# A change to a kernel

A Trainium2 kernel in raw Bass. Each change is traced through the code before it is run; then its result is given, and at the end why.

## The inputs

From the reference program:

~~~python
kernel_name = 'mk_adaln_attn_ffn_d2_seqx_r8_dee0a3'
~~~

The reference program's inputs, by name, type and shape:

~~~text
x: float32 [32, 32, 512]
cond_512: float32 [32, 64]
L0_cond_weights: float32 [4, 32, 32, 3]
L0_cond_biases: float32 [4, 32]
L0_cond_mod_w: float32 [4, 32, 64]
L0_cond_mod_b: float32 [4, 32]
L0_attn_Wqkv: float32 [6144, 512]
L0_attn_Wo: float32 [512, 4096]
L0_cond2_weights: float32 [4, 32, 32, 3]
L0_cond2_biases: float32 [4, 32]
L0_cond2_mod_w: float32 [4, 32, 64]
L0_cond2_mod_b: float32 [4, 32]
L0_ffn_weight: float32 [512, 512]
L0_ffn_lora_A: float32 [8, 512, 16]
L0_ffn_lora_B: float32 [8, 16, 512]
L0_ffn_gw1: float32 [32, 512]
L0_ffn_gb1: float32 [32]
L0_ffn_ln_gamma: float32 [32]
L0_ffn_ln_beta: float32 [32]
L0_ffn_gw2: float32 [8, 32]
L0_ffn_gb2: float32 [8]
L1_cond_weights: float32 [4, 32, 32, 3]
L1_cond_biases: float32 [4, 32]
L1_cond_mod_w: float32 [4, 32, 64]
L1_cond_mod_b: float32 [4, 32]
L1_attn_wq_a: float32 [128, 512]
L1_attn_q_a_ln_w: float32 [128]
L1_attn_wq_b: float32 [4096, 128]
L1_attn_wkv_a: float32 [96, 512]
L1_attn_kv_a_ln_w: float32 [32]
L1_attn_wkv_b: float32 [6144, 32]
L1_attn_wo: float32 [512, 4096]
L1_cond2_weights: float32 [4, 32, 32, 3]
L1_cond2_biases: float32 [4, 32]
L1_cond2_mod_w: float32 [4, 32, 64]
L1_cond2_mod_b: float32 [4, 32]
L1_ffn_W_base: float32 [512, 512]
L1_ffn_b_base: float32 [512]
L1_ffn_W_router: float32 [8, 512]
L1_ffn_A: float32 [8, 16, 512]
L1_ffn_B: float32 [8, 512, 16]
~~~

## The kernel

This version passes the check below. Parts that the changes do not touch are left out, as marked.

~~~python
import math
from contextlib import ExitStack
import numpy as np
# ... lines 4 to 9 stand in the diff
B, C, L = 32, 32, 512
P = 128
R = P // C
T = L // R
G = 4
NGROUP = B // G
TOK = B * C
NTILE = TOK // P
HALF = 512
NHALF = TOK // HALF
NET, LAYER, TAPS = 4, 4, 3
# ... lines 21 to 23 left out
HD, NH, NKV = 128, 32, 8
GQ = NH // NKV
# ... lines 26 to 43 left out
FFN_BANK = (4, 5, 6, 7, 0, 1, 2, 3)
# ... lines 45 to 69 left out
    return np.repeat(np.eye(R, dtype=np.float32), C, 0)
# ... lines 71 to 73 left out
NE, RANK, TOPK = 8, 16, 2
NGATE = 32
# ... lines 76 to 106 left out
        self.eng, self.sem, self.n = eng, sem, 0
# ... lines 108 to 112 left out
    def link(self, ins):
        self.mark(ins)
        self.wait()
# ... lines 116 to 123 stand in the diff
        stream = sb("stream", [P, B, T])
        xt = sb("xt", [P, R, TOK])
        wblk = sb("wblk", [P, NET, NBLKS, C])
        ident = sb("ident", [P, P])
# ... lines 128 to 131 left out
        cbias = sb("cbias", [P, NET, LAYER])
        NACT = 2 * G * (T + 2)
        acts = sb("acts", [P, 6 * NACT])
        act0, act1 = (acts[:, n * NACT:(n + 1) * NACT].rearrange("p (a g t) -> p a g t", a=2, g=G) for n in range(2))
# ... lines 136 to 147 stand in the diff
                self.at = 0
            def take(self, *shape, parts=P):
                n = int(np.prod(shape))
                v = arena[0:parts, self.at:self.at + n]
                self.at += n
                assert self.at <= ARENA, self.at
                if len(shape) == 1:
# ... lines 155 to 167 stand in the diff
        f1_in = sp0.take(R, NAT1)
        f1_out = sp0.take(R, P)
        f1_bias = sp0.take(1, R)
        sp1 = Spare()
        sp1.at = sp0.at
# ... lines 173 to 177 left out
        sp2.at = sp0.at
        late = sp2.take(4, TOK)
        sp3 = Spare()
        sp3.at = sp0.at
# ... lines 182 to 188 stand in the diff
        conv = Region()
        act4 = conv.take(2, G, T)
        setup = Region()
        setup.at = 2048
        wrep = setup.take(NET * LAYER, TAPS, C)
        factor = setup.take(TAPS, NBLKS)
        tmpw = setup.take(2, 12 * C)
# ... lines 196 to 203 left out
        dval = setup.take(NET * LAYER, B)
        att0 = Region()
        rot = att0.take(2, 2, HALF)
        qk = att0.take(1 + GQ, TOK)
# ... lines 208 to 214 stand in the diff
        nat = ffn.take(NTILE, NAT0)
        gate_a = ffn.take(NTILE, NGATE)
        gate_b = ffn.take(NTILE, NGATE)
        gate_p = ffn.take(NTILE, NE, NGATE)
# ... lines 219 to 234 left out
        rms = att1.take(4, NTILE)
        probs1 = att1.take(2, 16, C)
# ... lines 237 to 242 stand in the diff
        wo1 = att1b.take(2, GQ, R * P)
        probs1_t = fresh[:, :, :, :].rearrange("p b r c -> p (b r c)").rearrange(
            "p (a g j q) -> p a g j q", a=NTILE, g=GQ, j=G)
        made = fresh[:, :, :, :].rearrange("p b r c -> p (b r c)")
# ... lines 247 to 253 left out
        s_stream = [sem(f"stream_pair{i}_loaded") for i in range(NGROUP // 2)]
        s_const = sem("constants_made")
# ... lines 256 to 260 left out
        s_wblk = [sem(f"net{n}_conv_blocks_ready") for n in range(NET)]
# ... lines 262 to 267 left out
        s_turn = sem("conv_output_turned")
        s_xt = [sem(f"tokens_ready{p}") for p in range(2)]
# ... lines 270 to 278 stand in the diff
        s_score = sem("l0_scores_done")
        s_pull = sem("scores_turned")
# ... lines 281 to 283 left out
        s_exp = sem("exponentials_ready")
        s_recip = sem("row_sums_inverted")
# ... lines 286 to 292 stand in the diff
        s_nat = [sem(f"ffn{n}_token_products_done") for n in range(2)]
        s_natc = [sem(f"ffn{n}_token_products_copied") for n in range(2)]
# ... lines 295 to 306 left out
        s1_wo = [sem(f"l1_wo{p}_loaded") for p in range(2)]
# ... lines 308 to 330 left out
        s_back = [sem(f"stage{n}_turned_back") for n in range(4)]
        s_added = [sem(f"stage{n}_stream_updated") for n in range(4)]
        nets = [int(s[1]) for s in stages if s[0] == "c"]
        SOFT0 = 2 * NKV if "a0" in stages else 0
        def done(net, per):
            return nets.index(net) * per
# ... lines 337 to 344 stand in the diff
            for layer in range(LAYER):
                n, b = NBLK[layer], BLK0[layer]
                acc = wblk[:, net, b:b + n, :]
                t = tmp[:, 0:n * C].rearrange("p (n c) -> p n c", c=C)
                for k in range(TAPS):
                    w = wrep[:, net * LAYER + layer, k, :].unsqueeze(1).broadcast_to([P, n, C])
                    f = factor[:, k, b:b + n].unsqueeze(2).broadcast_to([P, n, C])
                    ch.link(eng.tensor_tensor(acc if k == 0 else t, w, f, ALU.mult))
                    if k:
                        last = eng.tensor_tensor(acc, acc, t, ALU.add)
                        if k < TAPS - 1:
                            ch.link(last)
                if layer < LAYER - 1:
                    ch.link(last)
            last.then_inc(s_wblk[net], 1)
        @block.sync
        def _(sp):
# ... lines 362 to 370 left out
            for i in range(NGROUP // 2):
                pair = slice(2 * i * G, 2 * (i + 1) * G)
                sp.dma_start(stream[:, pair, :], a["x"][:, pair, :]).then_inc(s_stream[i], 16)
            sp.dma_start(rope0[:, :, :], a["rope0"]).then_inc(s_const_loaded, 16)
# ... lines 375 to 392 stand in the diff
                sp.dma_start(f0_out, a["f0_out"]).then_inc(s_fw[0], 16)
                sp.dma_start(f0_rows[:, 0, :], a["f0_rows"]).then_inc(s_fw[0], 16)
            if "f1" in stages:
                sp.dma_start(f1_in, a["f1_in"]).then_inc(s_fw[1], 16)
                sp.dma_start(f1_out, a["f1_out"]).then_inc(s_fw[1], 16)
# ... lines 398 to 404 stand in the diff
                    sp.wait_ge(s_fdve[0], 4)
                sp.dma_start(a1_in, a["a1_in"]).then_inc(s1_w, 16)
# ... lines 407 to 412 left out
                if "f0" in stages:
                    sp.wait_ge(s_back[1], NGROUP)
# ... lines 415 to 420 left out
            if dump == "final":
                for i in range(NGROUP // 2):
                    pair = slice(2 * i * G, 2 * (i + 1) * G)
                    sp.wait_ge(s_added[3], 2 * i + 2)
                    sp.dma_start(out[:, pair, :], stream[:, pair, :]).then_inc(s_out, 16)
                sp.wait_ge(s_out, 16 * (NGROUP // 2))
            if dump == "stream":
                sp.wait_ge(s_added[nets[-1]], NGROUP)
                sp.dma_start(out, stream[:, :, :].rearrange("p b t -> p (b t)")).then_inc(s_out, 16)
                sp.wait_ge(s_out, 16)
            if dump == "xt":
                for p in range(2):
                    sp.wait_ge(s_xt[p], done(nets[-1], 4) + NGROUP // 2)
                sp.dma_start(out, xt[:, :, :].rearrange("p r n -> p (r n)")).then_inc(s_out, 16)
# ... lines 435 to 437 left out
        def _(pe):
# ... lines 439 to 446 left out
            def blk(net, layer, first, count=4):
                b = BLK0[layer] + first
# ... lines 449 to 456 stand in the diff
                    pe.wait_ge(s_in, done(net, 8) + g + 1)
                    x = act0[:, p]
# ... lines 459 to 463 left out
                for i in range(NGROUP // 2):
                    for p in range(2):
                        g = 2 * i + p
                        pe.wait_ge((s_eva, s_evd)[p][0], done(net, 4) + i + 1)
# ... lines 468 to 475 left out
                    for p in range(2):
                        g = 2 * i + p
                        pe.wait_ge(s_evd[1], done(net, 8) + g + 1)
# ... lines 479 to 487 left out
                    for p in range(2):
                        g = 2 * i + p
                        pe.wait_ge(s_eva[2], done(net, 8) + g + 1)
                        pe.wait_ge(s_evd[2], done(net, 8) + g + 1)
# ... lines 492 to 498 left out
                    for p in range(2):
                        g = 2 * i + p
                        pe.wait_ge((s_eva, s_evd)[p][3], done(net, 4) + i + 1)
                        if i:
                            pe.wait_ge(s_xt[p], done(net, 4) + i)
                        for j in range(G):
                            last = pe.transpose(ps[:, TURN[p], j * P:(j + 1) * P], act4[:, p, j, :], ident[:, :])
                        last.then_inc(s_turn, 1)
# ... lines 507 to 534 stand in the diff
                        if i:
                            pe.wait_ge(s_pull, 2 * (i - 1) + t + 1)
                        for m in range(4):
                            for j in range(G):
                                b = (4 * t + m) * G + j
                                last = pe.matmul(ps[32 * j:32 * j + 32, 3 + t, m * P:(m + 1) * P],
# ... lines 541 to 581 stand in the diff
                for p in range(2):
                    pe.wait_ge(s_xt[p], done(2 * n + 1, 4) + NGROUP // 2)
                pe.wait_ge(s_fw[n], 64)
# ... lines 585 to 591 left out
                def main(k):
                    half, r_out = k // 4, k % 4
# ... lines 594 to 596 left out
                def lora(k):
                    half, r_out = k // 4, k % 4
# ... lines 599 to 621 left out
            def attention1():
                for p in range(2):
                    pe.wait_ge(s_xt[p], done(2, 4) + NGROUP // 2)
                pe.wait_ge(s1_w, 80)
                pe.wait_ge(s1_wm, 48)
                def project(m):
                    o = ps[:, m // 2, (m % 2) * 256:(m % 2) * 256 + QA + QK1]
                    for r in range(R):
                        last = pe.matmul(o, xt[:, r, m * P:(m + 1) * P], a1_in[:, r, :],
                                         start=(r == 0), stop=(r == R - 1))
                    if m % 2:
                        last.then_inc(s1_nat, 1)
# ... lines 634 to 664 left out
                def queries(i, tiles):
                    for k in tiles:
                        if k >= 4 or i:
                            pe.wait_ge(s1_rot, 8 * i + k - 3)
                        g, half = k // 2, k % 2
# ... lines 670 to 683 left out
                def pv(i):
                    for half in range(2):
                        pe.wait_ge(s1_place, 2 * i + half + 1)
                        if i:
                            pe.wait_ge(s1_head, 2 * i + half - 1)
                        for m in range(4):
                            q = 4 * half + m
                            for g in range(GQ):
                                last = pe.matmul(ps[32 * g:32 * g + 32, 5 + half, m * P:(m + 1) * P],
                                                 values1[:, q, :], probs1_t[:, q, g, :, :].rearrange("k j q -> k (j q)"),
                                                 start=True, stop=True)
                        last.then_inc(s1_pv, 1)
# ... lines 696 to 713 left out
                for n in range(8):
                    half, r_out = n // 4, n % 4
# ... lines 716 to 719 left out
            def turn_back(stage, ready):
                for what, count in ready:
                    pe.wait_ge(what, count)
                for g in range(NGROUP):
# ... lines 724 to 728 left out
                    last.then_inc(s_back[stage], 1)
# ... lines 730 to 745 left out
        def _(act):
# ... lines 747 to 749 left out
            act.wait_ge(s_const, 2)
            act.activation(dval[:, :, :], ps[:, 1, :].rearrange("p (n b) -> p n b", b=B), ACT.Sqrt,
                           bias=eps[:, 0:1], scale=CONV_SCALE ** 2).then_inc(s_sqrt, 1)
            def conv_stack(net):
                if net == nets[0]:
                    act.wait_ge(s_scales, 1)
                for i in range(NGROUP // 2):
                    for layer, p in CONV_STEPS:
# ... lines 758 to 762 left out
                        dst = [act1[:, p], act2[:, p, 0], act3[:, p, 0], act4[:, p]][layer]
                        off = 0 if layer == 3 else 1
                        act.wait_ge(s_conv[layer], done(net, 16) + 2 * g + 1 if wide else done(net, 8) + g + 1)
                        for j in range(G):
                            b = g * G + j
                            bias = cbias[:, net, 3:4] if layer == 3 else mid_bias[:, net, layer, b:b + 1]
                            last = act.activation(dst[:, j, off:off + T], bank[:, j * T:(j + 1) * T],
                                                  ACT.Identity, bias=bias, scale=mid_scale[:, net, layer, b:b + 1])
# ... lines 771 to 800 stand in the diff
                    act.wait_ge(s_nat[n], q + 1)
                    act.activation(nat[:, 2 * q:2 * q + 2, 0:width],
                                   ps[:, q, :].rearrange("p (a b) -> p a b", a=2)[:, :, 0:width],
                                   ACT.Copy).then_inc(s_natc[n], 1)
# ... lines 805 to 816 left out
                for k in range(0, 8, 2):
                    half, r_out = k // 4, k % 4
# ... lines 819 to 823 left out
            def attention1():
                def copy_projection(q):
                    act.wait_ge(s1_nat, q + 1)
                    act.activation(nat1[:, 2 * q:2 * q + 2, :],
                                   ps[:, q, :].rearrange("p (a b) -> p a b", a=2)[:, :, 0:QA + QK1],
                                   ACT.Copy).then_inc(s1_natc, 1)
                def copy_query_weights(q):
                    act.wait_ge(s1_wq, q + 1)
                    act.activation(wq1[:, 16 * q:16 * q + 16, ROT:QK1],
                                   ps[:, 4 + q, :].rearrange("p (h l) -> p h l", l=LAT), ACT.Copy).then_inc(s1_wqc, 1)
# ... lines 834 to 875 left out
                for k in range(0, 8, 2):
                    half, r_out = k // 4, k % 4
# ... lines 878 to 893 left out
        def _(dve):
# ... lines 895 to 899 left out
            def zero_pads():
                rows_of = acts[:, :].rearrange("p (n t) -> p n t", t=T + 2)
                dve.memset(rows_of[:, :, 0:1], 0.0)
                dve.memset(rows_of[:, :, T + 1:T + 2], 0.0).then_inc(s_const, 1)
# ... lines 904 to 923 left out
            for k in range(3):
                src = s4 if k == 1 else d4
# ... lines 926 to 932 left out
            def conv_stack(net):
                for i in range(NGROUP // 2):
                    for layer, p in CONV_STEPS:
# ... lines 936 to 940 left out
                        dst = [act1[:, p], act2[:, p, 1], act3[:, p, 1], act4[:, p]][layer]
                        off = 0 if layer == 3 else 1
                        dve.wait_ge(s_conv[layer], done(net, 16) + 2 * g + 2 if wide else done(net, 8) + g + 1)
# ... lines 944 to 948 left out
                        if layer == 1:
# ... lines 950 to 953 left out
                            dve.wait_ge(s_eva[layer], done(net, 8) + g + 1)
                            end = act2[0:32, p, 0, :, 1]
                            last = dve.tensor_tensor(end, end, edge[0:32, net, samples], ALU.add)
# ... lines 957 to 963 stand in the diff
                    dve.transpose(probs[:, t, :, :].rearrange("p a b -> p (a b)"), ps[:, 3 + t, :])\
# ... lines 965 to 984 left out
            def attention0():
                cos = rope0[:, 0, :]
                sin = rope0[:, 1, :]
                def rotate(i, k):
                    dve.wait_ge(s_qkv, 12 * i + k + 1)
                    n = 10 * i + k
                    if n >= 2:
                        dve.wait_ge(s_rope, n - 1)
                    x = ps[:, k % 3, :].rearrange("p (b s) -> p b s", s=C)
                    y = rot[:, k % 2, :, :].rearrange("p a (b s) -> p a b s", s=C)
                    dve.tensor_tensor(y[:, 0], x, cos.unsqueeze(1).broadcast_to([P, HALF // C, C]), ALU.mult)
                    for h in range(2):
                        src, dst = slice(64 * h, 64 * h + 64), slice(64 - 64 * h, 128 - 64 * h)
# ... lines 998 to 1005 stand in the diff
                        if i + 1 < NKV:
# ... lines 1007 to 1009 left out
                        if k == 3:
# ... lines 1011 to 1022 stand in the diff
                    x = stream[:, g * G:(g + 1) * G, :]
                    dve.tensor_tensor(x, ps[:, TURN[g % 2], :].rearrange("p (b t) -> p b t", t=T), x, ALU.add)\
                        .then_inc(s_added[stage], 1)
            def over(x, shape):
                return x.unsqueeze(len(shape) - 1).broadcast_to(shape)
            def choose(v, first, second, m1, m2, key, top):
                shape = [P, NTILE, NE]
# ... lines 1030 to 1038 left out
            def gate0():
                row = lambda k, n: f0_rows[:, 0, k:k + n]
                tiles = [P, NTILE, NGATE]
                shape = [P, NTILE, NE]
                per_tile = lambda x: x.unsqueeze(1).broadcast_to([P, NTILE, x.shape[-1]])
                dve.wait_ge(s_fw[0], 64)
# ... lines 1045 to 1050 left out
                dve.tensor_reduce(col[:, 1, :], gate_b, AX.X, ALU.add).then_inc(s_gate[0], 1)
# ... lines 1052 to 1086 left out
            def gate1():
                shape = [P, NTILE, NE]
# ... lines 1089 to 1104 left out
            def ffn(n):
                (gate0, gate1)[n]()
                for k in range(1, 8, 2):
                    half, r_out = k // 4, k % 4
                    dve.wait_ge(s_ffn[n], k + 1)
                    dst = fresh[:, half * 16:half * 16 + 16, r_out, :]
                    src = ps[:, FFN_BANK[k], :].rearrange("p (b c) -> p b c", c=C)
# ... lines 1112 to 1116 left out
            def attention1():
# ... lines 1118 to 1141 left out
                def rotate(i, k):
# ... lines 1143 to 1150 left out
                    for h in range(2):
                        src, dst = slice(32 * h, 32 * h + 32), slice(32 - 32 * h, 64 - 32 * h)
# ... lines 1153 to 1179 left out
                for k in range(1, 8, 2):
                    half, r_out = k // 4, k % 4
# ... lines 1182 to 1184 left out
            for st in stages:
                if st[0] == "c":
# ... lines 1187 to 1194 stand in the diff
                    add_back(1)
                if st == "a1":
# ... lines 1197 to 1205 left out
        def _(pool):
# ... lines 1207 to 1209 left out
            def conv_stack(net):
                for g in range(NGROUP):
# ... lines 1212 to 1215 left out
                    if g >= 2:
                        pool.wait_ge(s_conv[0], done(net, 8) + g - 1)
# ... lines 1218 to 1226 stand in the diff
                    pool.tensor_tensor(probs[:, t], probs[:, t], causal[:, :].unsqueeze(1)
                                       .broadcast_to([P, 16, C]), ALU.add).then_inc(s_masked, 1)
            def soft_shift(i, n0, probs, stat):
                for t in range(2):
                    pool.wait_ge(s_max, n0 + 2 * i + t + 1)
                    pool.tensor_tensor(probs[:, t], probs[:, t], stat[:, t, 0, :].unsqueeze(2)
                                       .broadcast_to([P, 16, C]), ALU.subtract).then_inc(s_shift, 1)
# ... lines 1234 to 1238 left out
            def attention1():
# ... lines 1240 to 1243 left out
                def rope_add(i, k):
# ... lines 1245 to 1248 left out
                    pool.tensor_tensor(q1[i % 2][0:QK1, k // 2, (k % 2) * HALF:(k % 2 + 1) * HALF],
                                       rot1[0:QK1, k % 2, 0, :], rot1[0:QK1, k % 2, 1, :],
                                       ALU.add).then_inc(s1_rope, 1)
# ... lines 1252 to 1262 left out
            def attention0():
                def rope_add(i, k):
                    n = 10 * i + k
                    pool.wait_ge(s_rot, n + 1)
                    if i and k == 0:
# ... lines 1268 to 1275 stand in the diff
                        if i + 1 < NKV:
                            rope_add(i + 1, k)
                        if k == 1:
# ... lines 1279 to 1291 stand in the diff
def lay_out(inp):
    a = {}
    a["x"] = inp["x"].reshape(B, C, T, R).transpose(3, 1, 0, 2).reshape(P, B, T)
    a["style"] = inp["cond_512"].T
    nets = ["L0_cond", "L0_cond2", "L1_cond", "L1_cond2"]
# ... lines 1297 to 1308 left out
    a["wrep"] = contracted.reshape(C, n, TAPS, C)
    qkv = inp["L0_attn_Wqkv"].reshape((NH + 2 * NKV) * HD, T, R)
# ... lines 1311 to 1317 stand in the diff
    def out_of(x):
        return x.reshape(T, R, x.shape[1]).transpose(2, 1, 0)
# ... lines 1320 to 1365 left out
~~~

## The check

Each version is built for the chip and then run in the instruction-level simulator with its race detector on. The run must end, and the outputs must be finite and agree with the reference within bounds. A version can fail by a data race, a semaphore race, a deadlock, NaN or inf, wrong values, a read of memory that it has not written, or a refusal by the build. The simulator fills memory that was never written with NaN and refuses most reads of bytes that still belong to an earlier tile. The race detector takes semaphore waits and drains, with what follows from them, as order. Queue order serves between TensorE's matmuls and transposes, except in the row-tile case below; on another engine it does not order a compute instruction's write after an earlier compute instruction's read, whatever the distance. It also counts as data races, when nothing orders them, two engines on one PSUM bank and 32-partition quadrant, reads included; two matmuls from different row tiles of one tiling mode into one bank and quadrant; and two Pool instructions in which different Q7 cores both read or both write the same 16 partitions, the cores being counted from each operand's start partition. A wait on an engine's compute instruction covers its earlier compute instructions. Most reads of SBUF or PSUM bytes last written under another tensor's name are refused, padding included.

## Change 1, to the kernel above

~~~diff
--- before.py
+++ after.py
@@ -4,6 +4,7 @@
 import concourse.bass as bass
 from concourse import mybir
 F32 = mybir.dt.float32
+F32R = mybir.dt.float32r
 ACT = mybir.ActivationFunctionType
 ALU = mybir.AluOpType
 AX = mybir.AxisListType
@@ -116,8 +117,14 @@
 def build(nc, a, out, stages=("c0", "a0", "c1", "f0", "c2", "a1", "c3", "f1"), dump="final"):
     ctx = ExitStack()
     with ctx:
+        place = {}
         def sb(name, shape):
-            return ctx.enter_context(nc.sbuf_tensor(name, shape, F32))
+            at = place[name] = -(-nc.sbuf_base // 32) * 32
+            t = ctx.enter_context(nc.sbuf_tensor(name, shape, F32))
+            assert nc.sbuf_base == at + 4 * int(np.prod(shape[1:]))
+            return t
+        def rounded(name, shape, where, skip=0):
+            return nc.alloc_sbuf_tensor_at(name, shape, F32R, offset=place[where] + 4 * skip)
         def sem(name):
             return ctx.enter_context(nc.semaphore(name))
         ps = ctx.enter_context(nc.psum_tensor("ps", [P, 8, 512], F32))
@@ -136,12 +143,18 @@
         act2, act3 = (acts[:, n * NACT:(n + 2) * NACT].rearrange("p (a h g t) -> p a h g t", a=2, h=2, g=G)
                       for n in (2, 4))
         fresh = sb("fresh", [P, B, R, C])
-        w_qkv = sb("w_qkv", [P, 2, R, 6 * HD])
-        w_o = sb("w_o", [P, GQ, R, P])
+        WPART = 7 * HD
+        w_l0 = sb("w_l0", [P, 2 * R * WPART + GQ * R * P])
+        w_hi = rounded("w_hi", [P, R, WPART], "w_l0")
+        w_lo = rounded("w_lo", [P, R, WPART], "w_l0", R * WPART)
+        wo_lo = rounded("wo_lo", [P, GQ, R, P], "w_l0", 2 * R * WPART)
+        wo_hi = rounded("wo_hi", [P, GQ, R, P], "acts", R * WPART)
+        xt_hi = rounded("xt_hi", [P, R, TOK], "xt")
+        xt_lo = rounded("xt_lo", [P, NGROUP, R, P], "stream")
         rope0 = sb("rope0", [P, 2, C])
         causal = sb("causal", [P, C])
         eps = sb("eps", [P, 1])
-        ARENA = 18560
+        ARENA = 18496
         arena = sb("arena", [P, ARENA])
         class Region:
             def __init__(self):
@@ -155,13 +168,14 @@
                     return v
                 names = "abcd"[:len(shape)]
                 return v.rearrange(f"p ({' '.join(names)}) -> p {' '.join(names)}", **dict(zip(names, shape)))
-        spare = w_qkv[:, :, :, :].rearrange("p a r n -> p (a r n)")
+        NSPARE = 12 * R * HD
+        spare = w_l0[:, 0:NSPARE]
         class Spare(Region):
             def take(self, *shape):
                 n = int(np.prod(shape))
                 v = spare[:, self.at:self.at + n]
                 self.at += n
-                assert self.at <= 2 * R * 6 * HD, self.at
+                assert self.at <= NSPARE, self.at
                 names = "abcd"[:len(shape)]
                 return v.rearrange(f"p ({' '.join(names)}) -> p {' '.join(names)}", **dict(zip(names, shape)))
         sp0 = Spare()
@@ -182,7 +196,7 @@
         nat1 = sp3.take(NTILE, QA + QK1)
         keys_n = sp3.take(NTILE, QK1)
         tmp_k = sp3.take(2, NTILE, QA)
-        f1_main = w_o
+        f1_main = w_l0[:, NSPARE:NSPARE + R * R * P].rearrange("p (a r t) -> p a r t", a=R, r=R)
         rank_const = sb("rank_const", [P, NE])
         ones = sb("ones", [P, P])
         rms_eps = sb("rms_eps", [P, 2])
@@ -208,7 +222,11 @@
         vals = att0.take(2, NTILE, HD)
         probs = att0.take(2, 16, C)
         probs_t = att0.take(NTILE, GQ, G, C)
-        heads = att0.take(GQ, TOK)
+        h_hi = rounded("h_hi", [P, GQ, HALF], "arena", att0.at)
+        h_lo = rounded("h_lo", [P, GQ, HALF], "arena", att0.at + GQ * HALF)
+        assert setup.at <= att0.at
+        stage0 = att0.take(R, WPART)
+        att0.take(2 * GQ * HALF - R * WPART)
         stat = att0.take(2, 2, 16)
         ffn = Region()
         ffn.at = 2048
@@ -237,6 +255,8 @@
         values1 = att1.take(NTILE, LAT)
         q1 = [att1.take(GQ, TOK),
               acts[:, 2 * NACT:2 * NACT + GQ * TOK].rearrange("p (g n) -> p g n", g=GQ)]
+        stage1 = acts[:, 0:R * WPART]
+        assert R * WPART + GQ * R * P <= 6 * NACT
         flat = acts[:, 0:2 * 16 * C].rearrange("p (t n q) -> p t n q", t=2, n=16)
         att1b = Region()
         att1b.at = att1.at - GQ * TOK
@@ -270,9 +290,13 @@
         s_out = sem("outputs_written")
         s_const_loaded = sem("tables_loaded")
         s_zero = sem("zeros_made")
-        s_w0 = [sem(f"l0_qkv_weights{p}_loaded") for p in range(2)]
-        s_wo = sem("l0_wo_loaded")
-        s_qkv = sem("l0_qkv_tile_done")
+        s_xhi = sem("l0_tokens_rounded")
+        s_wst = sem("l0_weights_loaded")
+        s_whi = sem("l0_weights_rounded")
+        s_wlo = sem("l0_weights_split")
+        s_again = sem("stream_loaded_again")
+        s_qkv = sem("l0_kq_tile_done")
+        s_vt = sem("l0_value_tile_done")
         s_rot = sem("l0_rotary_products_done")
         s_rope = sem("l0_rotary_sum_done")
         s_v = sem("l0_values_copied")
@@ -286,7 +310,8 @@
         s_prob = sem("probabilities_ready")
         s_pt = sem("probabilities_turned")
         s_pv = sem("l0_pv_done")
-        s_head = sem("l0_heads_copied")
+        s_hhi = sem("l0_heads_rounded")
+        s_head = sem("l0_heads_split")
         s_proj = sem("l0_projection_done")
         s_fresh = sem("l0_fresh_added")
         s_fw = [sem(f"ffn{n}_weights_loaded") for n in range(2)]
@@ -337,8 +362,18 @@
         block = ctx.enter_context(nc.Block())
         def tokens_of(g):
             return xt[:, :, g * P:(g + 1) * P].rearrange("t r (b c) -> t b r c", b=G)
+        def tokens_hi(g):
+            return xt_hi[:, :, g * P:(g + 1) * P].rearrange("t r (b c) -> t b r c", b=G)
+        def tokens_lo(g):
+            return xt_lo[:, g, :, :].rearrange("t r (b c) -> t b r c", b=G)
         def turned(p):
             return ps[:, TURN[p], :].rearrange("t (b r c) -> t b r c", b=G, r=R)
+        def part(i):
+            return 2 * i - 1 if i else 0
+        def part_o(i):
+            return min(2 * i + 2, 2 * NKV - 1)
+        def wcols(i):
+            return WPART if i % 2 == 0 else 5 * HD
         def latent(i):
             return xt[:, i, :] if i < R else late[:, i - R, :]
         def conv_blocks(eng, ch, tmp, net):
@@ -375,18 +410,24 @@
             sp.dma_start(causal[:, :], a["causal"]).then_inc(s_const_loaded, 16)
             sp.dma_start(rank_const[:, :], a["rank"]).then_inc(s_const_loaded, 16)
             if "a0" in stages:
+                sp.dma_start(stage0, a["w_qkv"][0]).then_inc(s_wst, 16)
+                def load_qkv(i):
+                    sp.wait_ge(s_wlo, part(i))
+                    n = wcols(i)
+                    sp.dma_start(stage1.rearrange("p (r n) -> p r n", r=R)[:, :, 0:n],
+                                 a["w_qkv"][i][:, :, 0:n]).then_inc(s_wst, 16)
+                for p in range(2):
+                    sp.wait_ge(s_xt[p], done(0, 4) + NGROUP // 2)
+                load_qkv(1)
                 for i in range(NKV):
-                    if i == 0:
-                        sp.dma_start(w_qkv[:, 0, :, :], a["w_qkv"][0]).then_inc(s_w0[0], 16)
-                    if i + 1 < NKV:
-                        if i >= 1:
-                            sp.wait_ge(s_qkv, 12 * i)
-                        sp.dma_start(w_qkv[:, (i + 1) % 2, :, :], a["w_qkv"][i + 1]).then_inc(s_w0[(i + 1) % 2], 16)
-                    if i >= 1:
-                        sp.wait_ge(s_proj, 8 * i)
-                    sp.dma_start(w_o[:, :, :, :], a["w_o"][i]).then_inc(s_wo, 16)
-            if "a0" in stages:
-                sp.wait_ge(s_qkv, 12 * NKV)
+                    sp.wait_ge(s_wlo, part_o(i))
+                    sp.dma_start(stage1[:, 0:GQ * R * P], a["w_o"][i].rearrange("d g r t -> d (g r t)"))\
+                        .then_inc(s_wst, 16)
+                    if i + 2 < NKV:
+                        load_qkv(i + 2)
+                sp.wait_ge(s_qkv, 10 * NKV)
+                sp.wait_ge(s_vt, 2 * NKV)
+                sp.dma_start(stream[:, :, :], a["x"]).then_inc(s_again, 16)
             if "f0" in stages:
                 sp.dma_start(f0_in, a["f0_in"]).then_inc(s_fw[0], 16)
                 sp.dma_start(f0_main, a["f0_main"]).then_inc(s_fw[0], 16)
@@ -398,7 +439,7 @@
                 sp.dma_start(f1_bias[:, 0, :], a["f1_bias"]).then_inc(s_fw[1], 16)
                 if "a0" in stages:
                     sp.wait_ge(s_proj, 8 * NKV)
-                sp.dma_start(f1_main[:, :, :, :], a["f1_main"]).then_inc(s_fw[1], 16)
+                sp.dma_start(f1_main, a["f1_main"]).then_inc(s_fw[1], 16)
             if "a1" in stages:
                 if "f0" in stages:
                     sp.wait_ge(s_fact[0], 4)
@@ -449,8 +490,8 @@
                 return wblk[:, net, b:b + count, :].rearrange("p n c -> p (n c)")
             def conv_stack(net):
                 pe.wait_ge(s_wblk[net], 1)
-                if net == NET - 1 and "a1" in stages:
-                    pe.wait_ge(s_const, 3)
+                if net in (1, 3) and f"a{net // 2}" in stages:
+                    pe.wait_ge(s_const, 3 + (net // 2 if "a0" in stages else 0))
                 def first(i, p):
                     g = 2 * i + p
                     o = ps[:, NARROW[p], :]
@@ -507,28 +548,42 @@
                         if g + 2 < NGROUP:
                             first(i + 1, p)
             def attention0(net):
-                def qkv(i):
-                    pe.wait_ge(s_w0[i % 2], 16 * (i // 2 + 1))
-                    for k in range(12):
-                        if k < 3 and i:
-                            pe.wait_ge(s_rot, 10 * i) if k == 0 else pe.wait_ge(s_v, 2 * (i - 1) + k)
+                def keys_queries(i, tiles):
+                    pe.wait_ge(s_wlo, part(i) + 1)
+                    for k in tiles:
+                        if k < 3 and i >= 2:
+                            pe.wait_ge(s_fresh, 8 * (i - 2) + (7, 8, 8)[k])
+                        if k < 3 and i == 1:
+                            pe.wait_ge(s_v, (4, 4, 4)[k])
                         if k >= 3:
                             pe.wait_ge(s_rot, 10 * i + k - 2)
-                        o = ps[:, k % 3, :]
-                        if k < 10:
-                            chunk, half = k // 2, k % 2
+                        chunk, half = k // 2, k % 2
+                        cols = slice(chunk * HD, (chunk + 1) * HD)
+                        for r in range(R):
+                            x_hi = xt_hi[:, r, half * HALF:(half + 1) * HALF]
+                            x_lo = xt_lo[:, half * G:(half + 1) * G, r, :]
+                            for n, (w, x) in enumerate(((w_hi, x_hi), (w_hi, x_lo), (w_lo, x_hi))):
+                                last = pe.matmul(ps[:, k % 3, :], w[:, r, cols], x,
+                                                 start=(r == 0 and n == 0), stop=(r == R - 1 and n == 2))
+                        last.then_inc(s_qkv, 1)
+                def values(i):
+                    for v in range(4):
+                        if v < 3 and i:
+                            pe.wait_ge(s_fresh, 8 * (i - 1) + 2 + v)
+                        if v < 3 and i == 0:
+                            pe.wait_ge(s_rot, (9, 10, 8)[v])
+                        if v == 3:
+                            pe.wait_ge(s_v, 2 * i + 1)
+                        for m in range(2):
+                            tile = 2 * v + m
                             for r in range(R):
-                                last = pe.matmul(o, w_qkv[:, i % 2, r, chunk * HD:(chunk + 1) * HD],
-                                                 xt[:, r, half * HALF:(half + 1) * HALF],
-                                                 start=(r == 0), stop=(r == R - 1))
-                        else:
-                            for m in range(4):
-                                tile = 4 * (k - 10) + m
-                                for r in range(R):
-                                    last = pe.matmul(o[:, m * HD:(m + 1) * HD], xt[:, r, tile * P:(tile + 1) * P],
-                                                     w_qkv[:, i % 2, r, 5 * HD:6 * HD],
-                                                     start=(r == 0), stop=(r == R - 1))
-                        last.then_inc(s_qkv, 1)
+                                x_hi = xt_hi[:, r, tile * P:(tile + 1) * P]
+                                x_lo = xt_lo[:, tile, r, :]
+                                for n, (x, w) in enumerate(((x_hi, w_hi), (x_hi, w_lo), (x_lo, w_hi))):
+                                    last = pe.matmul(ps[:, (2, 0, 1, 2)[v], m * 2 * HD:(m + 1) * 2 * HD], x,
+                                                     w[:, r, 5 * HD:7 * HD],
+                                                     start=(r == 0 and n == 0), stop=(r == R - 1 and n == 2))
+                        last.then_inc(s_vt, 1)
                 def scores(i):
                     pe.wait_ge(s_rope, 10 * (i + 1))
                     for t in range(2):
@@ -541,41 +596,51 @@
                                                  qk[:, 0, b * C:(b + 1) * C], qk[:, 1:1 + GQ, b * C:(b + 1) * C],
                                                  start=True, stop=True)
                         last.then_inc(s_score, 1)
-                def pv(i):
-                    if i:
-                        pe.wait_ge(s_fresh, 8 * i)
-                    pe.wait_ge(s_v, 2 * i + 2)
-                    for q in range(NTILE):
+                def pv(i, tiles):
+                    pe.wait_ge(s_v, 4 * (i // 2) + 4)
+                    for q in tiles:
                         if q % 4 == 0:
                             pe.wait_ge(s_pt, 2 * i + q // 4 + 1)
-                        if q >= 2:
+                        if i or q >= 2:
                             pe.wait_ge(s_head, 8 * i + q - 1)
                         pe.matmul(ps[:, 5 + q % 2, :], vals[:, i % 2, q, :],
                                   probs_t[:, q, :, :, :].rearrange("k g j q -> k (g j q)"),
                                   start=True, stop=True).then_inc(s_pv, 1)
-                def project(i):
-                    pe.wait_ge(s_wo, 16 * (i + 1))
-                    for n in range(8):
-                        half, r = n // 4, n % 4
-                        pe.wait_ge(s_head, 8 * i + (4, 7, 8)[n] if n < 3 else 8 * i + 8)
-                        if n >= 3:
-                            pe.wait_ge(s_fresh, 8 * i + n - 2)
+                def project(i, half):
+                    pe.wait_ge(s_wlo, part_o(i) + 1)
+                    pe.wait_ge(s_head, 8 * i + 4 * half + 4)
+                    for r in range(R):
+                        n = 4 * half + r
+                        if i or half:
+                            pe.wait_ge(s_fresh, 8 * i + n - 3)
+                        if half == 0 and r and i + 1 < NKV:
+                            pe.wait_ge(s_rot, 10 * (i + 1) + (9, 10, 8)[r - 1])
+                        if half and r and i % 2 and i + 1 < NKV:
+                            pe.wait_ge(s_v, 2 * (i + 1) + (4, 2, 3)[r - 1])
                         for g in range(GQ):
-                            last = pe.matmul(ps[:, (7, 5, 6)[n % 3], :], w_o[:, g, r, :],
-                                             heads[:, g, half * HALF:(half + 1) * HALF],
-                                             start=(g == 0), stop=(g == GQ - 1))
+                            for m, (w, x) in enumerate(((wo_hi, h_hi), (wo_hi, h_lo), (wo_lo, h_hi))):
+                                last = pe.matmul(ps[:, (7, 2, 0, 1)[r], :], w[:, g, r, :], x[:, g, :],
+                                                 start=(g == 0 and m == 0), stop=(g == GQ - 1 and m == 2))
                         last.then_inc(s_proj, 1)
                 for p in range(2):
                     pe.wait_ge(s_xt[p], done(net, 4) + NGROUP // 2)
-                qkv(0)
+                keys_queries(0, range(10))
+                values(0)
                 scores(0)
                 for i in range(NKV):
                     if i + 1 < NKV:
-                        qkv(i + 1)
-                    pv(i)
-                    project(i)
+                        keys_queries(i + 1, range(8))
+                    pv(i, range(4))
+                    if i + 1 < NKV:
+                        keys_queries(i + 1, range(8, 10))
+                    project(i, 0)
+                    pv(i, range(4, 6))
                     if i + 1 < NKV:
                         scores(i + 1)
+                    pv(i, range(6, 8))
+                    if i % 2 and i + 1 < NKV:
+                        values(i + 1)
+                    project(i, 1)
             def ffn(n):
                 w_in, width, lora_at = ((f0_in, NAT0, NGATE), (f1_in, NAT1, NE))[n]
                 w_main, w_out = ((f0_main, f0_out), (f1_main, f1_out))[n]
@@ -771,30 +836,55 @@
                         last.then_inc(s_eva[layer], 1)
                     g = 2 * i
                     act.wait_ge(s_turn, done(net, 8) + g + 1)
-                    act.activation(tokens_of(g), turned(0), ACT.Copy).then_inc(s_xt[0], 1)
+                    if net:
+                        act.activation(tokens_of(g), turned(0), ACT.Copy).then_inc(s_xt[0], 1)
+                    else:
+                        act.activation(tokens_hi(g), turned(0), ACT.Copy).then_inc(s_xhi, 1)
+                        act.wait_ge(s_wst, 16)
+                        act.activation(w_hi[:, i, :], stage0[:, i, :], ACT.Copy).then_inc(s_whi, 1)
             def attention0():
                 def values(i):
-                    for v in range(2):
-                        act.wait_ge(s_qkv, 12 * i + 11 + v)
-                        if i >= 2:
-                            act.wait_ge(s_pv, 8 * (i - 1))
-                        act.activation(vals[:, i % 2, 4 * v:4 * v + 4, :].rearrange("p a b -> p (a b)"),
-                                       ps[:, (10 + v) % 3, :], ACT.Copy).then_inc(s_v, 1)
+                    for v in range(4):
+                        act.wait_ge(s_vt, 2 * i + v + 1)
+                        if i:
+                            act.wait_ge(s_pv, 8 * i)
+                        act.activation(vals[:, :, 2 * v:2 * v + 2, :],
+                                       ps[:, (2, 0, 1, 2)[v], :].rearrange("p (m h d) -> p h m d", m=2, h=2),
+                                       ACT.Copy).then_inc(s_v, 1)
+                def round_qkv(i):
+                    act.wait_ge(s_wst, 16 * (part(i) + 1))
+                    act.wait_ge(s_qkv, 10 * i)
+                    act.wait_ge(s_vt, 4 * ((i - 1) // 2) + 4)
+                    n = wcols(i)
+                    stage = stage1.rearrange("p (r n) -> p r n", r=R)
+                    for r in range(R):
+                        act.activation(w_hi[:, r, 0:n], stage[:, r, 0:n], ACT.Copy).then_inc(s_whi, 1)
+                def round_o(i):
+                    act.wait_ge(s_wst, 16 * (part_o(i) + 1))
+                    if i:
+                        act.wait_ge(s_proj, 8 * i)
+                    for g in range(GQ):
+                        act.activation(wo_hi[:, g, :, :].rearrange("d r t -> d (r t)"),
+                                       stage1[:, g * R * P:(g + 1) * R * P], ACT.Copy).then_inc(s_whi, 1)
                 values(0)
+                round_qkv(1)
                 for i in range(NKV):
                     for t in range(2):
                         act.wait_ge(s_shift, 2 * i + t + 1)
                         x = probs[:, t, :, :].rearrange("p a b -> p (a b)")
                         act.activation(x, x, ACT.Exp, scale=R0_SCALE).then_inc(s_exp, 1)
-                    if i + 1 < NKV:
-                        values(i + 1)
+                    round_o(i)
                     for q in range(NTILE):
                         act.wait_ge(s_pv, 8 * i + q + 1)
-                        if i:
-                            act.wait_ge(s_proj, 8 * i)
-                        act.activation(heads[:, :, q * P:(q + 1) * P],
+                        if q % 4 == 0 and (i or q):
+                            act.wait_ge(s_proj, 8 * i + q)
+                        act.activation(h_hi[:, :, (q % 4) * P:(q % 4 + 1) * P],
                                        ps[:, 5 + q % 2, :].rearrange("d (g n) -> d g n", g=GQ),
-                                       ACT.Copy).then_inc(s_head, 1)
+                                       ACT.Copy).then_inc(s_hhi, 1)
+                    if i % 2 and i + 1 < NKV:
+                        values(i + 1)
+                    if i + 2 < NKV:
+                        round_qkv(i + 2)
             def ffn(n):
                 width = (NAT0, NAT1)[n]
                 for q in range(4):
@@ -957,7 +1047,15 @@
                         last.then_inc(s_evd[layer], 1)
                     g = 2 * i + 1
                     dve.wait_ge(s_turn, done(net, 8) + g + 1)
-                    dve.tensor_copy(tokens_of(g), turned(1)).then_inc(s_xt[1], 1)
+                    if net:
+                        dve.tensor_copy(tokens_of(g), turned(1)).then_inc(s_xt[1], 1)
+                        continue
+                    ch.link(dve.tensor_copy(tokens_hi(g), turned(1)))
+                    dve.tensor_tensor(tokens_lo(g), turned(1), tokens_hi(g).bitcast(F32), ALU.subtract)\
+                        .then_inc(s_xt[1], 1)
+                    dve.wait_ge(s_xhi, i + 1)
+                    dve.tensor_tensor(tokens_lo(g - 1), turned(0), tokens_hi(g - 1).bitcast(F32), ALU.subtract)\
+                        .then_inc(s_xt[0], 1)
             def soft_pull(i, n0, probs):
                 for t in range(2):
                     dve.wait_ge(s_score, n0 + 2 * i + t + 1)
@@ -998,8 +1096,22 @@
                         last = dve.tensor_tensor(y[dst, 1], x[src],
                                                  sin[src].unsqueeze(1).broadcast_to([64, HALF // C, C]), ALU.mult)
                     last.then_inc(s_rot, 1)
+                def split_heads(i, tiles):
+                    for q in tiles:
+                        dve.wait_ge(s_hhi, 8 * i + q + 1)
+                        cols = slice((q % 4) * P, (q % 4 + 1) * P)
+                        dve.tensor_tensor(h_lo[:, :, cols], ps[:, 5 + q % 2, :].rearrange("d (g n) -> d g n", g=GQ),
+                                          h_hi[:, :, cols].bitcast(F32), ALU.subtract).then_inc(s_head, 1)
+                def add_projection(i, tiles):
+                    for n in tiles:
+                        half, r = n // 4, n % 4
+                        dve.wait_ge(s_proj, 8 * i + n + 1)
+                        dst = fresh[:, half * 16:half * 16 + 16, r, :]
+                        dve.tensor_tensor(dst, ps[:, (7, 2, 0, 1)[r], :].rearrange("p (b c) -> p b c", c=C), dst,
+                                          ALU.add).then_inc(s_fresh, 1)
                 for k in range(10):
                     rotate(0, k)
+                dve.wait_ge(s_zero, 2)
                 for i in range(NKV):
                     soft_pull(i, 0, probs)
                     for k in range(10):
@@ -1011,12 +1123,11 @@
                             soft_sum(i, 0, probs, stat)
                         if k == 6:
                             soft_turn(i, 0, probs, probs_t, s_pv, 8)
-                    for n in range(8):
-                        half, r = n // 4, n % 4
-                        dve.wait_ge(s_proj, 8 * i + n + 1)
-                        dst = fresh[:, half * 16:half * 16 + 16, r, :]
-                        dve.tensor_tensor(dst, ps[:, (7, 5, 6)[n % 3], :].rearrange("p (b c) -> p b c", c=C), dst,
-                                          ALU.add).then_inc(s_fresh, 1)
+                        if k == 7:
+                            split_heads(i, range(4))
+                    add_projection(i, range(4))
+                    split_heads(i, range(4, 8))
+                    add_projection(i, range(4, 8))
             def add_back(stage):
                 for g in range(NGROUP):
                     dve.wait_ge(s_back[stage], g + 1)
@@ -1187,8 +1298,10 @@
                     conv_stack(int(st[1]))
                 if st == "a0":
                     dve.wait_ge(s_const_loaded, 48)
-                    dve.wait_ge(s_zero, 2)
                     attention0()
+                    dve.wait_ge(s_wlo, 16)
+                    zero_pads()
+                    dve.wait_ge(s_again, 16)
                     add_back(0)
                 if st == "f0":
                     ffn(0)
@@ -1218,9 +1331,8 @@
                     pool.tensor_tensor(act0[:, g % 2, :, 1:T + 1], stream[:, g * G:(g + 1) * G, :],
                                        in_scale[:, net, 0, g * G:(g + 1) * G].unsqueeze(2).broadcast_to([P, G, T]),
                                        ALU.mult).then_inc(s_in, 1)
-                if net == nets[0]:
-                    for later in nets[1:]:
-                        conv_blocks(pool, ch, tmpw[:, 1, :], later)
+                    if net == nets[0] and g in (3, 5, 7) and (g - 1) // 2 < len(nets):
+                        conv_blocks(pool, ch, tmpw[:, 1, :], nets[(g - 1) // 2])
             def soft_mask(i, n0, probs):
                 for t in range(2):
                     pool.wait_ge(s_pull, n0 + 2 * i + t + 1)
@@ -1268,8 +1380,29 @@
                         pool.wait_ge(s_score, 2 * i)
                     pool.tensor_tensor(qk[:, k // 2, (k % 2) * HALF:(k % 2 + 1) * HALF], rot[:, k % 2, 0, :],
                                        rot[:, k % 2, 1, :], ALU.add).then_inc(s_rope, 1)
+                stage = stage1.rearrange("p (r n) -> p r n", r=R)
+                def split_qkv(i):
+                    n = wcols(i)
+                    src = stage if i else stage0
+                    for r in range(R):
+                        pool.wait_ge(s_whi, R * part(i) + r + 1)
+                        last = pool.tensor_tensor(w_lo[:, r, 0:n], src[:, r, 0:n], w_hi[:, r, 0:n].bitcast(F32),
+                                                  ALU.subtract)
+                    last.then_inc(s_wlo, 1)
+                def split_o(i):
+                    for g in range(GQ):
+                        pool.wait_ge(s_whi, R * part_o(i) + g + 1)
+                        last = pool.tensor_tensor(wo_lo[:, g, :, :].rearrange("d r t -> d (r t)"),
+                                                  stage1[:, g * R * P:(g + 1) * R * P],
+                                                  wo_hi[:, g, :, :].rearrange("d r t -> d (r t)").bitcast(F32),
+                                                  ALU.subtract)
+                    last.then_inc(s_wlo, 1)
+                split_qkv(0)
+                pool.memset(fresh[:, :, :, :], 0.0).then_inc(s_zero, 1)
+                pool.memset(probs_t[:, :, :, :, :], 0.0).then_inc(s_zero, 1)
                 for k in range(10):
                     rope_add(0, k)
+                split_qkv(1)
                 for i in range(NKV):
                     soft_mask(i, 0, probs)
                     for k in range(10):
@@ -1279,13 +1412,14 @@
                             soft_shift(i, 0, probs, stat)
                         if k == 4:
                             soft_scale(i, 0, probs, stat)
+                        if k == 7:
+                            split_o(i)
+                    if i + 2 < NKV:
+                        split_qkv(i + 2)
             for st in stages:
                 if st[0] == "c":
                     conv_stack(int(st[1]))
                 if st == "a0":
-                    pool.wait_ge(s_xt[1], done(0, 4) + NGROUP // 2)
-                    pool.memset(fresh[:, :, :, :], 0.0).then_inc(s_zero, 1)
-                    pool.memset(probs_t[:, :, :, :, :], 0.0).then_inc(s_zero, 1)
                     attention0()
                 if st == "a1":
                     attention1()
@@ -1311,7 +1445,8 @@
     q = qkv[:NH * HD].reshape(NKV, GQ, HD, T, R)
     k = qkv[NH * HD:(NH + NKV) * HD].reshape(NKV, 1, HD, T, R)
     v = qkv[(NH + NKV) * HD:].reshape(NKV, 1, HD, T, R)
-    a["w_qkv"] = np.concatenate([k, q, v], 1).transpose(0, 3, 4, 1, 2).reshape(NKV, T, R, 6 * HD)
+    v2 = np.concatenate([v, np.roll(v, -1, 0)], 1)
+    a["w_qkv"] = np.concatenate([k, q, v2], 1).transpose(0, 3, 4, 1, 2).reshape(NKV, T, R, 7 * HD)
     a["w_o"] = inp["L0_attn_Wo"].reshape(T, R, NKV, GQ, HD).transpose(2, 4, 3, 1, 0)
     def into(x):
         return x.reshape(x.shape[0], T, R).transpose(1, 2, 0)
~~~

### Trace

1. Hunks in order.
 - F32R is added. `sb` records addresses, and `rounded` lays float32r tensors over them.
 - `w_l0` replaces `w_qkv` and `w_o`. `w_hi`, `w_lo`, `wo_lo` lie over `w_l0`, `wo_hi` over `acts`, `xt_hi` over `xt`, `xt_lo` over `stream`. ARENA is 18496.
 - `spare` and `f1_main` become slices of `w_l0`.
 - `heads` becomes `h_hi`/`h_lo` in the arena, with `stage0` over the same words. `stage1` is the head of `acts`.
 - Semaphores `s_xhi`, `s_wst`, `s_whi`, `s_wlo`, `s_again`, `s_vt`, `s_hhi` appear. `s_qkv` is renamed "l0_kq_tile_done".
 - sync: staged weight loads and a reload of `stream`. `f1_main` loses its index.
 - PE: `s_const` wait for nets 1 and 3; `keys_queries`, `values`, split `pv` and `project`; banks 0-2, 5-7.
 - ACT: token rounding, `values`, `round_qkv`, `round_o`, `h_hi`.
 - DVE: `tokens_lo`, `split_heads`, `add_projection`, a second `zero_pads`.
 - Pool: `conv_blocks` moved into the loop; `split_qkv`, `split_o`; the memsets moved. The host's `w_qkv` gets seven chunks.

2. Arena and overlays. att0 runs rot 2048, qk 5120, vals 2048, probs 1024, probs_t 4096, so `h_hi` starts at 14336. Two times 2048 words reaches 18432, and stat adds 64, giving 18496 = ARENA. `stage0` takes 3584 of the 4096, and the filler take is 512. `wo_hi` ends at 3584 + 2048 = 5632 of the 6240 words of `acts`. `w_l0` has 2·4·896 + 2048 = 9216 words, and `wo_lo` begins at 7168. `f1_main` covers 6144 to 8192, inside it. Total SBUF cannot be formed because NBLKS and several `sb` lines are left out; growth is 4096 − 256 = 3840 bytes.

3. Does a read meet another tensor's name? `stream` is reloaded whole after `s_qkv` 80 and `s_vt` 16, and `add_back(0)` waits `s_again` 16. `xt` is rewritten by net 1 under `tokens_of`. `acts` pads come back through `zero_pads()`, after `s_wlo` 16 and DVE's own `s_proj` 64 wait; PE waits `s_const` 3 in net 1 and 4 in net 3. These reads follow writes under their own name.

4. Staging order. Parts run qkv0 = 0, qkv1 = 1, o0 = 2, qkv2 = 3, o1 = 4, up to qkv7 = 13, o6 = 14, o7 = 15. Each load after the first waits `s_wlo` at its part number, so the previous part has been split. Only one load on `s_wst` is in flight at a time, which meets the Trainium skill's warning about two DMAs filling one semaphore's count. `round_qkv(2)` waits `s_qkv` 20 and `s_vt` 4, hence PE is finished with `w_hi` for heads 0 and 1. Consistent.

5. Projection and key banks. `project(i, 1)` leaves banks 7, 2, 0, 1 for n = 4..7. The next `keys_queries(j)` waits `s_fresh` 8(j−2) + 7, 8, 8 for banks 0, 1, 2; these cover n = 6, 7 and 5. For j = 1 it waits `s_v` 4, after all value tiles of head 0. No bank is reused early here.

6. Count `s_qkv`. The removed `qkv(i)` incremented it 12 times per head: ten key/query tiles and two value tiles. The new `keys_queries` does `last.then_inc(s_qkv, 1)` for k in 0..9, ten per head, and `values` increments `s_vt`. The new users agree with ten: `act.wait_ge(s_qkv, 10 * i)` and `sp.wait_ge(s_qkv, 10 * NKV)`. Is every other user converted? The DVE `rotate` in `attention0` is printed and no hunk changes its first line: `dve.wait_ge(s_qkv, 12 * i + k + 1)`. The hunk there starts at `last = dve.tensor_tensor(y[dst, 1], ...`, with the wait above it.

7. Head 0: `rotate(0, k)` waits k + 1, which matches ten tiles. The count is 10 after `keys_queries(0, range(10))`. `values(0)` waits `s_rot` 9, 10, 8 and `s_v` 1, all reachable. `scores(0)` follows once `s_rope` is 10.

8. Head 1, which the DVE rotates during its trip i = 0. `rotate(1, 0)` waits 13, that is tiles 0, 1, 2 of head 1. PE at k = 3 waits `s_rot` 11, so that passes with nothing to spare. At k = 4 PE waits `s_rot` 12, and `rotate(1, 1)` needs `s_qkv` 14, given by k = 3. At k = 7 PE waits `s_rot` 15, and `rotate(1, 4)` needs 17, given by k = 6. Tile 7 brings the count to 18, enough for `rotate(1, 5)`.

9. PE next runs `pv(0, range(4))`. Its third tile waits `s_head` 1, from `split_heads(0, range(4))`, which DVE does at k == 7 of the same trip. The first line of the DVE loop body, `if i + 1 < NKV:`, has its rotation call on a left-out line; Pool's printed twin calls `rope_add(i + 1, k)` first and only then the work for k. Under that order DVE must finish `rotate(1, 6)` and `rotate(1, 7)` before `split_heads`. `rotate(1, 6)` waits 12 + 6 + 1 = 19, but PE has issued only eight head-1 tiles, count 18. Tile 8 stands after `pv(0, range(4))` in PE order.

10. So PE waits `s_head` 1 and DVE waits `s_qkv` 19, each blocked behind the other. With the right base, `rotate(1, 7)` would wait 18, exactly the eight tiles issued before `pv`, so the PE split at 8 fits ten per head.

11. Does another order of the hidden DVE call escape? If `split_heads` ran before the sixth rotation, PE would reach tiles 8 and 9 and the count would be 20. `rotate(1, 8)` then needs 21, which only head 2 can give. `project(0, 0)` at r = 1 waits `s_rot` 10 + 9 = 19, that is `rotate(1, 8)`, ahead of head 2 in PE order. Blocked again. For the final head, `rotate(7, 9)` would ask 94 of at most 80 increments, so no ordering satisfies it.

12. Anything met earlier? `h_hi` overwrites `stage0` only after `s_pv`, behind PE's `s_wlo` wait on Pool's split. Pool's `probs_t` memset lies at 10240 to 14336, away from `act4` at 0 to 1024; the left-out setup takes decide whether it meets setup data, so nothing is claimed. Operands are SBUF or PSUM for DVE and ACT, and SBUF only for Pool.

13. Weighing: the stale multiplier in `rotate` blocks on every schedule during the first head. A space refusal or a race in hidden lines is only possible. The forecast is that DVE and PE stop, each waiting for the other's semaphore.

Verdict before the run: it deadlocks (chance of passing: 3 in 100).

### Result

The version deadlocked.

~~~text
DeadlockException: Deadlock detected!
simulate(): machine quiescent with 37 timeline(s) still parked — deadlock:
  core 0 I-5254: parked on SemWait { wait: SyncWait { sync_type: semaphore, id: 155, ant_name: Some("l0_pv_done"), wait_mode: sem_ge_imm, wait_value: Some(1), wait_reg: None }, receive_overhead_ns: 8 }
  core 0 I-6525: parked on SemWait { wait: SyncWait { sync_type: semaphore, id: 141, ant_name: Some("l0_kq_tile_done"), wait_mode: sem_ge_imm, wait_value: Some(19), wait_reg: None }, receive_overhead_ns: 11 }
  core 0 I-786: parked on SemWait { wait: SyncWait { sync_type: semaphore, id: 154, ant_name: Some("probabilities_turned"), wait_mode: sem_ge_imm, wait_value: Some(1), wait_reg: None }, receive_overhead_ns: 29 }
[cut]
~~~

## Trying a fix

Steps 6 and 8 to 10 found it. `l0_kq_tile_done` 19 is DVE's `rotate(1, 6)`, asking 12 + 6 + 1. PE is parked earlier than forecast, on `probabilities_turned` 1 in `pv(0, range(4))`; ACT awaits `l0_pv_done` 1. The message is cut. The repair must count ten per head.

~~~diff
--- before.py
+++ after.py
@@ -1085,5 +1085,5 @@
                 sin = rope0[:, 1, :]
                 def rotate(i, k):
-                    dve.wait_ge(s_qkv, 12 * i + k + 1)
+                    dve.wait_ge(s_qkv, 10 * i + k + 1)
                     n = 10 * i + k
                     if n >= 2:
~~~

With base ten, `rotate(1, 6)` and `rotate(1, 7)` need 17 and 18, both issued before `pv(0, range(4))`, and the last wait is 80 of 80. The printed waits for staging, head halves and banks then form no cycle. The wait also becomes exact for each tile, so no bank is read early. What remains is a race or a stale name in left-out lines, or a precision fault that the deadlock hid; passing is more likely than not. Chance of passing: 77 in 100.

The patched version passed the check.

The run confirms that ten per head is the right base and that no printed wait forms a second deadlock; it does not prove each hunk alone or a run on a chip, where the patched version was not tried. The patch cures the fault: the wait again names the tile that `rotate` reads. It adds no extra order and gives up no overlap or part of the change. No second printed wait keeps base 12.

## Why change 1 failed

A wait's base must follow the number of increments that its producer gives per trip, a rule that comes from the code. Before the change `qkv(i)` raised `s_qkv` twelve times per head, value tiles included, so base 12 named the right tile. A chip would hang too, since the Trainium skill's page on debugging hangs lists unsatisfiable semaphore waits as a cause (not run).

The trace in hindsight. The forecast was right, and by the true cause. Step 6 decided it; steps 7, 8 and the 94 of 80 in step 11 recount correctly. Step 10 is false in "So PE waits `s_head` 1": PE stops earlier, at the first tile of `pv(0, range(4))`, on `s_pt` 1, because `soft_turn` at `k == 6` likely comes after `rotate(1, 6)`. Step 9 rested on a left-out DVE call, read from Pool's twin. If `soft_turn` raises `s_pt`, as its name and arguments suggest, the message settles that order. The space total and the hidden setup takes of steps 2 and 12 did no harm in the patched version under this check.

To carry over. When a change alters how many increments a semaphore gets per loop trip, list every wait on it, those outside the hunks included, and recompute each base for the second and last trips.
